# MoE slot path: reciprocal standard deviation on VectorE, two-half softmax, new row-bank schedule, and the rotation tables on GpSimd

A Trainium2 kernel in raw Bass, reviewed for correctness before it was run.

## The reference

~~~python
import numpy as np
import jax
import jax.numpy as jnp
def _softmax(x, axis=-1):
    return jax.nn.softmax(x, axis=axis)
def _gelu(x):
    return jax.nn.gelu(x, approximate=True)
def _silu(x):
    return jax.nn.silu(x)
def _sigmoid(x):
    return jax.nn.sigmoid(x)
def _layernorm(x, axis=-1, eps=1e-05):
    m = jnp.mean(x, axis=axis, keepdims=True)
    v = jnp.var(x, axis=axis, keepdims=True)
    return (x - m) / jnp.sqrt(v + eps)
def _scatter_add(tgt, idx, src, axis=0):
    return tgt.at[idx].add(src)
def _segment_sum(src, seg, n):
    return jax.ops.segment_sum(src, seg, n)
kernel_name = 'mk_macaron_d1_jaxref_r8_5de910'
def setup_inputs(seed: int=0):
    np.random.seed(seed)
    _w = jnp.asarray
    def _L0_attn_setup():
        import jax, jax.numpy as jnp
        import numpy as np
        BATCH, SEQ, D_MODEL, STATE_DIM = (8, 256, 128, 128)
        def _cayley_circulant_eigenvalues(a_params, n):
            half_n = n // 2
            a_full = jnp.zeros((n,), dtype=a_params.dtype)
            a_full = a_full.at[1:half_n].set(a_params[:half_n - 1])
            a_full = a_full.at[half_n + 1:].set(-a_params[:half_n - 1][::-1])
            omega = jnp.fft.fft(a_full).imag
            w2 = omega * omega
            denom = 1.0 + w2
            return ((1.0 - w2) / denom + 1j * (-2.0 * omega / denom)).astype(jnp.complex64)
        key = jax.random.key(seed)
        k1, k2, k3, k4 = jax.random.split(key, 4)
        u = jax.random.normal(k1, (BATCH, SEQ, D_MODEL), dtype=jnp.float32)
        a_params = jax.random.normal(k2, (STATE_DIM // 2,), dtype=jnp.float32) * 0.1
        B_w = jax.random.normal(k3, (STATE_DIM, D_MODEL), dtype=jnp.float32) / np.sqrt(D_MODEL).astype(np.float32)
        C_w = jax.random.normal(k4, (D_MODEL, STATE_DIM), dtype=jnp.float32) / np.sqrt(STATE_DIM).astype(np.float32)
        D = jnp.zeros((D_MODEL,), dtype=jnp.float32)
        return {'u': u, 'a_params': a_params, 'B_w': B_w, 'C_w': C_w, 'D': D}
    _L0_attn_in = _L0_attn_setup()
    def _L0_ffn_setup():
        import jax, jax.numpy as jnp
        import numpy as np
        B, S, D = (4, 256, 128)
        E = 8
        F = 512
        T = B * S
        CAP = 160
        key = jax.random.key(seed)
        k1, k2, k3, k4 = jax.random.split(key, 4)
        inputs = jax.random.normal(k1, (B, S, D), dtype=jnp.float32)
        gate_w = jax.random.normal(k2, (D, E), dtype=jnp.float32) / np.sqrt(D)
        w1 = jax.random.normal(k3, (E, D, F), dtype=jnp.float32) / np.sqrt(D)
        w2 = jax.random.normal(k4, (E, F, D), dtype=jnp.float32) / np.sqrt(F)
        return {'inputs': inputs, 'gate_w': gate_w, 'w1': w1, 'w2': w2}
    _L0_ffn_in = _L0_ffn_setup()
    _d = {'L0_attn_u': _L0_attn_in['u'], 'L0_attn_a_params': _L0_attn_in['a_params'], 'L0_attn_B_w': _L0_attn_in['B_w'], 'L0_attn_C_w': _L0_attn_in['C_w'], 'L0_attn_D': _L0_attn_in['D'], 'L0_ffn_gate_w': _L0_ffn_in['gate_w'], 'L0_ffn_w1': _L0_ffn_in['w1'], 'L0_ffn_w2': _L0_ffn_in['w2']}
    _x0 = _d['L0_attn_u']
    _d['L0_attn_u'] = jax.random.normal(jax.random.fold_in(jax.random.key(seed), 1), (8, 512, 128), dtype=_x0.dtype)
    del _x0
    return _d
def reference(L0_attn_u, L0_attn_a_params, L0_attn_B_w, L0_attn_C_w, L0_attn_D, L0_ffn_gate_w, L0_ffn_w1, L0_ffn_w2):
    def _L0_attn_ref(u, a_params, B_w, C_w, D):
        import jax, jax.numpy as jnp
        import numpy as np
        BATCH, SEQ, D_MODEL, STATE_DIM = (8, 256, 128, 128)
        def _cayley_circulant_eigenvalues(a_params, n):
            half_n = n // 2
            a_full = jnp.zeros((n,), dtype=a_params.dtype)
            a_full = a_full.at[1:half_n].set(a_params[:half_n - 1])
            a_full = a_full.at[half_n + 1:].set(-a_params[:half_n - 1][::-1])
            omega = jnp.fft.fft(a_full).imag
            w2 = omega * omega
            denom = 1.0 + w2
            return ((1.0 - w2) / denom + 1j * (-2.0 * omega / denom)).astype(jnp.complex64)
        n = B_w.shape[0]
        lambdas = _cayley_circulant_eigenvalues(a_params, n)
        Bu = jnp.einsum('bsd,nd->bsn', u, B_w)
        def step(h, bu_t):
            Wh = jnp.fft.ifft(lambdas * jnp.fft.fft(h.astype(jnp.float32))).real.astype(h.dtype)
            h_new = Wh + bu_t
            return (h_new, h_new)
        h0 = jnp.zeros((u.shape[0], n), dtype=u.dtype)
        _, hs = jax.lax.scan(step, h0, jnp.swapaxes(Bu, 0, 1))
        y = jnp.einsum('sbn,dn->bsd', hs, C_w) + D * u
        return y
    def _L0_ffn_ref(inputs, gate_w, w1, w2):
        import jax, jax.numpy as jnp
        import numpy as np
        B, S, D = (4, 256, 128)
        E = 8
        F = 512
        T = B * S
        CAP = 160
        tokens = inputs.reshape(-1, D)
        logits = tokens @ gate_w
        probs = jax.nn.softmax(logits, axis=-1)
        expert_idx = jnp.argmax(probs, axis=-1)
        mask1 = jax.nn.one_hot(expert_idx, E, dtype=tokens.dtype)
        pos = (jnp.cumsum(mask1, axis=0) - 1.0).astype(jnp.int32)
        sec_mask = mask1[:, :, None] * jax.nn.one_hot(pos, CAP, dtype=tokens.dtype)
        combine_weights = probs[:, :, None] * sec_mask
        expert_input = jnp.einsum('tec,td->ecd', sec_mask, tokens)
        h = jax.nn.relu(jnp.einsum('ecd,edf->ecf', expert_input, w1))
        expert_output = jnp.einsum('ecf,efd->ecd', h, w2)
        out = jnp.einsum('tec,ecd->td', combine_weights, expert_output)
        return out.reshape(inputs.shape)
    x = L0_attn_u
    x = x + 0.5 * _L0_ffn_ref(_layernorm(x, axis=-1), L0_ffn_gate_w, L0_ffn_w1, L0_ffn_w2)
    x = x + _L0_attn_ref(_layernorm(x, axis=-1), L0_attn_a_params, L0_attn_B_w, L0_attn_C_w, L0_attn_D)
    x = x + 0.5 * _L0_ffn_ref(_layernorm(x, axis=-1), L0_ffn_gate_w, L0_ffn_w1, L0_ffn_w2)
    return x
_drawn_inputs = setup_inputs
def setup_inputs(seed=0):
    import zlib
    import numpy as np
    out = dict(_drawn_inputs(seed))
    spreads = {'L0_attn_D': (0.0, 0.8)}
    factors = {}
    for name, (base, spread) in spreads.items():
        noise = np.random.default_rng([zlib.crc32(name.encode()), seed]).standard_normal(out[name].shape)
        drawn = base * np.exp(spread * noise) if base else spread * noise
        out[name] = jnp.asarray(drawn.astype(out[name].dtype))
    for name, factor in factors.items():
        out[name] = (out[name] * factor).astype(out[name].dtype)
    return out
~~~

## The kernel before

This version passed the check below.

Parts that the change does not touch are left out, as marked.

~~~python
import concourse.bass as bass
from concourse import mybir
from contextlib import ExitStack
def macaron_moe_ssm_kernel(nc, x_in, x_turned, x_spaced, a_params, b_w, c_w, c_w_turned, d_skip, gate_w, w1, w2,
                           const_center, const_first, const_early, const_late, out):
    F32, F16, BF16, I16, I32, U32 = (mybir.dt.float32, mybir.dt.float16, mybir.dt.bfloat16, mybir.dt.int16,
                                     mybir.dt.int32, mybir.dt.uint32)
    ALU, ACT, AX = mybir.AluOpType, mybir.ActivationFunctionType, mybir.AxisListType.X
    NB, SEQ, D = x_in.shape
    E, _, F = w1.shape
    P = 128
    T = NB * SEQ
    TB = SEQ // P
    NG = SEQ // TB
    PITCH = D + E
    ROW = D + 2
    NT = T // P
    CAP = 160
    SLOTS = E * CAP
    NS = SLOTS // P
    FC = F // P
    HC = FC // 2
    Q = 32
    SW = 64
    NSTRIP = SLOTS // SW
    PIECES = [[(0, NB)], [(0, 3), (3, 6), (6, NB)]]
    TURNED = [(0, 4), (4, NB)]
    HALF = NT // 2
    ROUTE_FROM = PIECES[1][0][1]
    RATED = [(0, 1), (1, 3), (3, 5), (5, NB)]
    RANKS = [2, 6]
    AHEAD = 4
    W1_BANK = [0, 1, 0, 1, 0, 1, 3, 3]
    SKIP = 2.0 * T
    EPS = 1e-5
    ctx = ExitStack()
    with ctx:
        def sb(name, shape, dt=F32):
            return ctx.enter_context(nc.sbuf_tensor(name, shape, dt))
        def sem(name):
            return ctx.enter_context(nc.semaphore(name))
        pair = [ctx.enter_context(nc.psum_tensor(f"pair{i}", [P, 1024], F32)) for i in range(4)]
# ... lines 43 to 103 left out
        tok_high = sb("tok_high", [SW, NSTRIP])
        tok = sb("tok", [P, NS], U32)
        xg = sb("xg", [P, NS, D])
        xcT = sb("xcT", [P, SLOTS])
        gstat = sb("gstat", [P, NS, 6])
        gmv = sb("gmv", [P, NS, 2])
        gsd = sb("gsd", [P, NS])
        table_load = sb("table_load", [P, 2])
        grs = sb("grs", [P, NS])
        lg = sb("lg", [P, NS, E])
        lgx = sb("lgx", [P, NS])
        pe_ = sb("prob_e", [P, NS, E])
        psm = sb("prob_sum", [P, NS])
        prc = sb("prob_rc", [P, NS])
        gscale = sb("gscale", [P, NS])
        hT = sb("hT", [P, 2, FC, CAP])
        eoT = sb("eoT", [P, SLOTS])
        xnew = sb("xnew", [P, NS, ROW])
        om = sb("om", [P, 4])
        c1 = sb("c1", [P, TB + 1])
        s1 = sb("s1", [P, TB + 1])
        ct = sb("ct", [P, NG + 1])
        st = sb("st", [P, NG + 1])
        tmp = sb("tmp", [P, 2, NG // 2])
        xj = sb("xj", [P, TB, D])
        xj_part = sb("xj_part", [P, TB, D])
        vt = sb("vt", [P, TB, P])
        gg = sb("gg", [P, 2, PITCH])
        gt_part = sb("gt_part", [P, TB, PITCH])
        gt = sb("gt", [P, TB, PITCH])
        eye_gate = sb("eye_gate", [P, PITCH])
        tab = sb("tab", [P, E + TB * PITCH])
        tab0 = sb("tab0", [P, PITCH + E])
# ... lines 137 to 152 left out
        x1_dram = nc.dram_tensor("x1_scratch", [T, ROW], F32, kind="Internal").ap()
        x_rows = x_in.rearrange("b s d -> (b s) d")
        out_rows = out.rearrange("b s d -> (b s) d")
        def tiles(rows, b):
            return rows[b * SEQ:(b + 1) * SEQ, :].rearrange("(p c) d -> p c d", c=TB)
        warm_set, eps_set, place_set, d_center = sem("warm_set"), sem("eps_set"), sem("place_set"), sem("d_center")
        d_first, d_early, d_late, d_gate, d_par, d_bw, d_cw, d_cwT, d_dsk = (
            sem(f"d_{n}") for n in ("first", "early", "late", "gate", "par", "bw", "cw", "cwT", "dsk"))
        d_w1 = [sem(f"d_w1_{i}") for i in range(E // 2)]
        d_w2 = [sem(f"d_w2_{i}") for i in range(2)]
        d_xt = [sem(f"d_xt{q}") for q in range(NB // 2)]
        d_x1 = [sem(f"d_x1_{b}") for b in range(NB)]
        d_x = [sem(f"d_x_{b}") for b in range(NB)]
        d_fill = sem("d_fill")
        d_gather = [sem(f"d_gather{j}") for j in range(NS)]
        d_scatter = sem("d_scatter")
        d_out = sem("d_out")
        pool_set, pool_chain, dve_chain, rev_set = sem("pool_set"), sem("pool_chain"), sem("dve_chain"), sem("rev_set")
        gate_ps, gate_sb, omega_ps = sem("gate_ps"), sem("gate_sb"), sem("omega_ps")
        cg_ps, cg_sb, bh_ps, x0_sb, gh_ps, gg_sb = (sem(n) for n in ("cg_ps", "cg_sb", "bh_ps", "x0_sb", "gh_ps",
                                                                      "gg_sb"))
        xj_r, vt_ps, vt_sb, k_ps, k_sb, k0_sb, gate_parts, out_table = (
            sem(n) for n in ("xj_r", "vt_ps", "vt_sb", "k_ps", "k_sb", "k0_sb", "gate_parts", "out_table"))
        logits = sem("logits")
        lgT_ps, lgT_sb = sem("lgT_ps"), sem("lgT_sb")
        def piece(n, k):
            return n * len(PIECES[0]) + k
        def hot_parts(n, k):
            t0, t1 = (b * TB for b in PIECES[n][k])
            return [(t0, (t0 + t1) // 2), ((t0 + t1) // 2, t1)] if n == 0 else [(t0, t1)]
        def parts_before(n, k):
            return sum(len(hot_parts(m, j)) for m in range(2) for j in range(len(PIECES[m])) if (m, j) < (n, k))
        marked, ranked, rank_read, hot, placed, indexed = (sem(n) for n in ("marked", "ranked", "rank_read", "hot",
                                                                            "placed", "indexed"))
        w1c_ps, w1c_sb = sem("w1c_ps"), sem("w1c_sb")
        rated, slotT_ps, slotT_sb, slot_logits = (sem(n) for n in ("rated", "slotT_ps", "slotT_sb", "slot_logits"))
        gsd_r, lg_r, pe_r = (sem(n) for n in ("gsd_r", "lg_r", "pe_r"))
        h_ps, h_sb, eo_ps, eo_sb, row_ps, row_sb = (sem(n) for n in ("h_ps", "h_sb", "eo_ps", "eo_sb", "row_ps",
                                                                     "row_sb"))
        xvar, u_first, ssd_r, snb_r, u_r = (sem(n) for n in ("xvar", "u_first", "ssd_r", "snb_r", "u_r"))
        uT_ps, uT_sb, v_ps, va_r, z_r = (sem(n) for n in ("uT_ps", "uT_sb", "v_ps", "va_r", "z_r"))
        zs_r, state_r, lag_ps, y_ps, y_read, x2_r = (sem(n) for n in ("zs_r", "state_r", "lag_ps", "y_ps", "y_read",
                                                                      "x2_r"))
        def y_pair(b):
            return pair[b % 2][:, :].rearrange("p (h c) -> p h c", h=2)
        def y_of(b):
            return y_pair(b)[:, :, E:E + 2 * PITCH].rearrange("p h (r c) -> p h r c", c=PITCH)
        def u_gates(b):
            both = pair[b % 2][:, :].rearrange("p (h c) -> p h c", h=2)
            return both[:, :, 0:2 * PITCH + 2 * E].rearrange("p h (k c) -> p h k c", c=E)[:, :, 0::2 * PITCH // E + 1, :]
        def experts_before(j):
            return -(-(j + 1) * P // CAP)
        def tiles_before(e):
            return -(-(e + 1) * CAP // P)
        def steps(text):
            return [(word[0], int(word[1])) for word in text.split()]
        pe_steps = steps("i0 x1 c6 i1 x2 c7 u0 i2 d0 i3 u1 i4 l0 l1 u2 i5 d1 i6 i7 l2 l3 l4 l5 u3 i8 d2 i9 l6 l7 l8 l9 "
                         "u4 o0 o1 d3 u5 o2 o3 d4 o4 u6 o5 d5 u7 o6 d6 o7 d7 o8 o9")
        dve_steps = steps("s0 i0 s1 i1 s2 i2 s3 i3 s4 i4 d0 s5 i5 s6 i6 s7 i7 i8 d1 i9 d2 l0 f0 o0 p0 o1 d3 p1 "
                          "o2 p2 o3 d4 p3 o4 p4 o5 d5 o6 d6 o7 d7 o8 o9 p5 p6")
        act_steps = steps("i0 c6 i1 c7 u0 i2 i3 u1 i4 u2 i5 i6 i7 u3 i8 i9 g0 e0 u4 u5 u6 u7")
        block = ctx.enter_context(nc.Block())
        @block.sync
        def _(sp):
            sp.dma_start(center[:, :], const_center).then_inc(d_center, 16)
            for q in range(NB // 2):
                two = slice(q * 2 * SEQ, (q + 1) * 2 * SEQ)
                sp.dma_start(xt[:, two], x_turned[:, two]).then_inc(d_xt[q], 16)
            sp.dma_start(ce[:, :], const_early).then_inc(d_early, 16)
            for i in range(E // 2):
                h = slice(2 * i, 2 * i + 2)
                sp.dma_start(w1s[:, h, :], w1[h].rearrange("e d f -> d e f")).then_inc(d_w1[i], 16)
            sp.dma_start(bw[:, :], b_w).then_inc(d_bw, 16)
# ... lines 226 to 230 left out
            for b in range(NB):
                sp.dma_start(x1[:, b * TB:(b + 1) * TB, :], tiles(x_spaced, b)).then_inc(d_x[b], 16)
            for b in range(NB):
                sp.wait_ge(xvar, b + 1)
                sp.dma_start(tiles(x1_dram, b), x1[:, b * TB:(b + 1) * TB, :]).then_inc(d_fill, 16)
            sp.wait_ge(d_fill, 16 * NB)
            sp.wait_ge(d_scatter, 16 * NS)
            for b in range(NB):
                sp.dma_start(x1[:, b * TB:(b + 1) * TB, :], tiles(x1_dram, b)).then_inc(d_x1[b], 16)
            for b in range(NB):
                sp.wait_ge(x2_r, b + 1)
                sp.dma_start(tiles(out_rows, b), x2[:, b * TB:(b + 1) * TB, :]).then_inc(d_out, 16)
            sp.wait_ge(d_out, 16 * NB)
            sp.wait_ge(d_scatter, 16 * NS * 2)
        @block.gpsimd
        def _(pool):
            links = [0]
            def link(ins):
                links[0] += 1
                ins.then_inc(pool_chain, 1)
                pool.wait_ge(pool_chain, links[0])
            nc.gpsimd.memset(eps[:, :], EPS).then_inc(eps_set, 1)
            for n in range(2):
                for mask in restart[n]:
                    link(nc.gpsimd.memset(mask[:, :, :], 1.0))
                    nc.gpsimd.memset(mask[:, :, 0:1], 0.0)
            pool.wait_ge(d_first, 16)
            nc.gpsimd.tensor_copy(rev_bf[:, :], rev).then_inc(rev_set, 1)
            nc.gpsimd.tensor_copy(ident_bf[:, :], ident)
            pool.wait_ge(d_early, 16)
            nc.gpsimd.tensor_copy(before_bf[:, :], before_p)
            nc.gpsimd.tensor_copy(after_bf[:, :], after_p).then_inc(pool_set, 1)
            nc.gpsimd.tensor_copy(strip_no[:, :, :], iota_strip.unsqueeze(2).broadcast_to([P, NSTRIP, NT]))
            nc.gpsimd.tensor_copy(token_half[:, :], token_code).then_inc(pool_set, 1)
            nc.gpsimd.memset(xg[:, :, :], 0.0).then_inc(pool_set, 1)
            pool.wait_ge(gate_sb, 1)
            nc.gpsimd.tensor_copy(eye_gate[:, 0:D], ident)
            nc.gpsimd.tensor_copy(eye_gate[:, D:PITCH], gate_c[:, 0:E])
            nc.gpsimd.tensor_copy(tab[:, 0:E], gate_c[:, 0:E])
            nc.gpsimd.tensor_copy(tab0[:, PITCH:PITCH + E], gate_c[:, 0:E]).then_inc(gate_parts, 1)
            def gather(n):
                pool.wait_ge(indexed, n + 1)
                pool.wait_ge(pool_set, 3)
                if n == 1:
                    pool.wait_ge(d_out, 16 * NB)
                    pool.wait_ge(row_sb, NS)
                for j in range(NS):
                    pool.indirect_dma_start(xg[:, j, :], None, (x_rows, out_rows)[n],
                                            bass.IndirectOffsetOnAxis(ap=tok[:, j:j + 1], axis=0),
                                            bounds_check=T - 1, oob_is_err=False).then_inc(d_gather[j], 16)
            def scatter(n):
                if n == 0:
                    pool.wait_ge(d_fill, 16 * NB)
                for j in range(NS):
                    pool.wait_ge(row_sb, n * NS + j + 1)
                    pool.indirect_dma_start((x1_dram, out_rows)[n],
                                            bass.IndirectOffsetOnAxis(ap=tok[:, j:j + 1], axis=0),
                                            xnew[:, j, 0:(ROW, D)[n]], None,
                                            bounds_check=T - 1, oob_is_err=False).then_inc(d_scatter, 16)
            gather(0)
            scatter(0)
            gather(1)
            scatter(1)
        @block.scalar
        def _(act):
            act.dma_start(gate[:, :], gate_w).then_inc(d_gate, 16)
            act.dma_start(par[:, :], a_params.rearrange("(n o) -> n o", o=1)).then_inc(d_par, 16)
            act.dma_start(cf[:, :], const_first).then_inc(d_first, 16)
            act.dma_start(dsk[:, :], d_skip.rearrange("(n o) -> n o", o=1)).then_inc(d_dsk, 16)
            act.wait_ge(eps_set, 1)
            nc.scalar.activation(table_load[:, 0:1], eps[:, 0:1], ACT.Sqrt)
            for k, (b0, b1) in enumerate(TURNED):
                rows = (b1 - b0) * Q
                act.wait_ge(lgT_ps, k + 1)
                nc.scalar.copy(lgT[0:rows, k, :], bank[2 + k][0:rows, :]).then_inc(lgT_sb, 1)
            act.wait_ge(d_early, 16)
            nc.scalar.copy(place_no[:, :, :], iota_place.unsqueeze(2).broadcast_to([P, SW, NT])).then_inc(place_set, 1)
            def copy_w1(e):
                act.wait_ge(w1c_ps, e + 1)
                nc.scalar.copy(w1s[:, e, :], bank[W1_BANK[e]][:, :]).then_inc(w1c_sb, 1)
            for e in range(AHEAD):
                copy_w1(e)
            act.wait_ge(cg_ps, 1)
            nc.scalar.copy(cwT[:, D:D + E], bank[4][:, 0:E]).then_inc(cg_sb, 1)
            act.wait_ge(bh_ps, 1)
            nc.scalar.copy(xj[:, 0, :], bank[6][:, 0:D]).then_inc(x0_sb, 1)
            act.wait_ge(gh_ps, 1)
            nc.scalar.copy(gg[:, :, :], bank[4][:, 0:2 * PITCH].rearrange("p (k c) -> p k c", k=2)).then_inc(gg_sb, 1)
            for e in range(AHEAD, E - 2):
                copy_w1(e)
            def slots(n):
                def slot_in(j):
                    act.wait_ge(slotT_ps, n * NS + j + 1)
                    nc.scalar.copy(xcT[:, j * P:(j + 1) * P],
                                   bank[j % 2][:, 0:P]).then_inc(slotT_sb, 1)
                def relu(e):
                    for half in range(2):
                        act.wait_ge(h_ps, n * 2 * E + 2 * e + half + 1)
                        if e >= 2:
                            act.wait_ge(eo_ps, n * E + e - 1)
                        nc.scalar.activation(hT[:, e % 2, half * HC:(half + 1) * HC, :],
                                             bank[4 + half][:, 0:HC * CAP]
                                             .rearrange("p (c s) -> p c s", c=HC), ACT.Relu).then_inc(h_sb, 1)
                for kind, i in act_steps:
                    if kind == "i":
                        slot_in(i)
                    elif kind == "c":
                        if n == 0:
                            copy_w1(i)
                    elif kind == "g":
                        act.wait_ge(rated, n * NS + NS)
                        nc.scalar.activation(gsd[:, :], gmv[:, :, 1], ACT.Sqrt, bias=eps[:, 0:1]).then_inc(gsd_r, 1)
                        nc.scalar.activation(table_load[:, 1:2], eps[:, 0:1], ACT.Exp)
                    elif kind == "e":
                        act.wait_ge(lg_r, n + 1)
                        nc.scalar.activation(pe_[:, :, :], lg[:, :, :], ACT.Exp).then_inc(pe_r, 1)
                    else:
                        relu(i)
            slots(0)
            act.wait_ge(vt_ps, 1)
            nc.scalar.copy(vt[:, :, :], bank[5][:, :].rearrange("p (j f) -> p j f", j=TB)).then_inc(vt_sb, 1)
            act.wait_ge(k_ps, 1)
            nc.scalar.copy(tab[:, E + PITCH:E + 2 * PITCH], bank[4][:, PITCH:2 * PITCH])
            nc.scalar.copy(tab[:, E + 2 * PITCH:E + 4 * PITCH], bank[6][:, 0:2 * PITCH]).then_inc(k_sb, 1)
            def copy_uT(b):
                act.wait_ge(uT_ps, b + 1)
                if b >= 2:
                    act.wait_ge(lag_ps, b - 1)
                nc.scalar.copy(uT[:, b % 2, :], bank[4][:, :]).then_inc(uT_sb, 1)
            def deviation(k):
                b0, b1 = RATED[k]
                for b in range(b0, b1):
                    act.wait_ge(d_x1[b], 16)
                nc.scalar.activation(ssd[:, b0:b1, :].rearrange("p b c -> p (b c)"), x1[:, b0 * TB:b1 * TB, D + 1],
                                     ACT.Sqrt, bias=eps[:, 0:1]).then_inc(ssd_r, 1)
            def normalise(b):
                act.wait_ge(snb_r, 1 + max(k for k in range(len(RATED)) if RATED[k][0] <= b))
                if b >= 3:
                    act.wait_ge(uT_ps, b - 2)
                for c in range(TB if b else TB // 2):
                    ins = nc.scalar.activation(u[:, b % 3, c, :], x1[:, b * TB + c, 0:D], ACT.Identity,
                                               bias=snb[:, b, c:c + 1], scale=srs[:, b, c:c + 1])
                ins.then_inc(u_r, 1)
            def copy_gates(b):
                act.wait_ge(y_ps, b + 1)
                if b < NB - 1:
                    act.wait_ge(x2_r, b + 1)
                nc.scalar.copy(lgu[:, b * TB:(b + 1) * TB, :].rearrange("p (h r) e -> p h r e", h=2), u_gates(b))
                nc.scalar.copy(lgy[:, b * TB:(b + 1) * TB, :].rearrange("p (h r) e -> p h r e", h=2),
# ... lines 380 to 385 left out
            for i in range(NB):
                if i + 1 < NB:
                    copy_uT(i + 1)
                if i + 2 < NB:
                    normalise(i + 2)
                if i >= 1:
                    copy_gates(i - 1)
                if i % 2 == 0 and i // 2 + 2 < len(RATED):
                    deviation(i // 2 + 2)
            copy_gates(NB - 1)
            slots(1)
        @block.vector
        def _(dve):
            links = [0]
            def link(ins):
                links[0] += 1
                ins.then_inc(dve_chain, 1)
                dve.wait_ge(dve_chain, links[0])
            V = nc.vector
            V.memset(ones_bf[:, :], 1.0)
# ... lines 406 to 408 left out
            V.tensor_copy(gate_c[:, 0:E], bank[5][:, 0:E]).then_inc(gate_sb, 1)
            def powers(c, s, first, last):
                for level in range(first, last):
                    m = 1 << level
                    V.tensor_scalar(tmp[:, 0, 0:m], s[:, 1:m + 1], s[:, m:m + 1], None, ALU.mult)
                    link(V.tensor_scalar(tmp[:, 1, 0:m], c[:, 1:m + 1], s[:, m:m + 1], None, ALU.mult))
                    V.scalar_tensor_tensor(c[:, m + 1:2 * m + 1], c[:, 1:m + 1], c[:, m:m + 1], tmp[:, 0, 0:m],
                                           ALU.mult, ALU.subtract)
                    link(V.scalar_tensor_tensor(s[:, m + 1:2 * m + 1], s[:, 1:m + 1], c[:, m:m + 1],
                                                tmp[:, 1, 0:m], ALU.mult, ALU.add))
            def eigenvalues():
                dve.wait_ge(omega_ps, 1)
                link(V.tensor_copy(om[:, 0:1], bank[5][:, E:E + 1]))
                link(V.tensor_tensor(om[:, 1:2], om[:, 0:1], om[:, 0:1], ALU.mult))
                link(V.tensor_scalar(om[:, 2:3], om[:, 1:2], 1.0, None, ALU.add))
                link(V.reciprocal(om[:, 3:4], om[:, 2:3]))
                link(V.tensor_scalar(om[:, 2:3], om[:, 1:2], -1.0, 1.0, ALU.mult, ALU.add))
                V.tensor_tensor(c1[:, 1:2], om[:, 2:3], om[:, 3:4], ALU.mult)
                link(V.scalar_tensor_tensor(s1[:, 1:2], om[:, 0:1], -2.0, om[:, 3:4], ALU.mult, ALU.mult))
                V.memset(ct[:, 0:1], 1.0)
                V.memset(st[:, 0:1], 0.0)
                powers(c1, s1, 0, 2)
                V.tensor_copy(ct[:, 1:2], c1[:, TB:TB + 1])
                V.tensor_copy(st[0:P // 2, 1:2], s1[0:P // 2, TB:TB + 1])
                link(V.tensor_scalar(st[P // 2:P, 1:2], s1[P // 2:P, TB:TB + 1], -1.0, None, ALU.mult))
            def lagged_inputs():
                dve.wait_ge(x0_sb, 1)
                for k in range(1, TB):
                    ins = V.tensor_scalar(xj_part[:, k, :], bank[6][:, D:2 * D], s1[:, k:k + 1], None, ALU.mult)
                link(ins)
                for k in range(1, TB):
                    ins = V.scalar_tensor_tensor(xj[:, k, :], bank[6][:, 0:D], c1[:, k:k + 1], xj_part[:, k, :],
                                                 ALU.mult, ALU.subtract)
                ins.then_inc(xj_r, 1)
            def outward_tables():
# ... lines 444 to 446 left out
                link(V.scalar_tensor_tensor(tab[:, E:E + PITCH], eye_gate[:, :], dsk[:, 0:1], bank[4][:, 0:PITCH],
                                            ALU.mult, ALU.add))
                V.tensor_copy(tab0[:, 0:PITCH], tab[:, E:E + PITCH]).then_inc(k0_sb, 1)
                dve.wait_ge(gg_sb, 1)
# ... lines 451 to 475 left out
            def mark(n, k, parts=(True, True)):
                b0, b1 = PIECES[n][k]
                if n == 0:
                    for g, (g0, g1_) in enumerate(TURNED):
                        dve.wait_ge(logits, 1 + g)
                        nb = g1_ - g0
                        turned = bank[2 + g][:, 0:TB * nb * Q].rearrange("p (c b q) -> p b c q", b=nb, q=Q)
# ... lines 483 to 500 left out
            def count_up(n, k):
                V.tensor_tensor_scan(counted[n][k][:, :, :].rearrange("p e t -> p (e t)"),
                                     restart[n][k][:, :, :].rearrange("p e t -> p (e t)"),
                                     chosen[n][k][:, :, :].rearrange("p e t -> p (e t)"), 0.0,
                                     ALU.mult, ALU.add).then_inc(marked, 1)
            def make_hot(n, k, parts=(True, True)):
                b0, b1 = PIECES[n][k]
# ... lines 508 to 536 left out
            def index(n):
# ... lines 538 to 547 left out
                for r in range(P // SW):
                    ins = V.scalar_tensor_tensor(tok[r * SW:(r + 1) * SW, :], tok_high[:, r::P // SW], float(HALF * P),
                                                 tok_low[:, r::P // SW], ALU.mult, ALU.add)
                ins.then_inc(indexed, 1)
            def slots(n):
                def slot_in(j):
                    dve.wait_ge(d_gather[j], 16 * (n + 1))
                    link(V.bn_stats(gstat[:, j, :], xg[:, j, :]))
                    V.bn_aggr(gmv[:, j, :], gstat[:, j, :]).then_inc(rated, 1)
                def rate_x(b):
                    dve.wait_ge(d_x[b], 16)
                    for c in range(TB):
                        ins = V.bn_stats(sstat[:, b % 2, c, :], x1[:, b * TB + c, 0:D])
                    link(ins)
                    for c in range(TB):
                        ins = V.bn_aggr(x1[:, b * TB + c, D:ROW], sstat[:, b % 2, c, :])
                    ins.then_inc(xvar, 1)
                def half_prob():
                    dve.wait_ge(gsd_r, n + 1)
                    link(V.reciprocal(grs[:, :], gsd[:, :]))
                    dve.wait_ge(slot_logits, n + 1)
                    link(V.tensor_tensor(lg[:, :, :], bank[2][:, 0:NS * E].rearrange("p (t e) -> p t e", e=E),
                                         grs[:, :].unsqueeze(2).broadcast_to([P, NS, E]), ALU.mult))
                    link(V.reduce_max(lgx[:, :], lg[:, :, :], axis=AX))
                    V.tensor_tensor(lg[:, :, :], lg[:, :, :], lgx[:, :].unsqueeze(2).broadcast_to([P, NS, E]),
                                    ALU.subtract).then_inc(lg_r, 1)
                def half_prob_end():
                    dve.wait_ge(pe_r, n + 1)
                    link(V.reduce_sum(psm[:, :], pe_[:, :, :], axis=AX))
                    link(V.reciprocal(prc[:, :], psm[:, :]))
                    link(V.scalar_tensor_tensor(gscale[:, :], grs[:, :], 0.5, prc[:, :], ALU.mult, ALU.mult))
                for kind, i in dve_steps:
                    if kind == "i":
                        slot_in(i)
                    elif kind == "s":
                        if n == 0:
                            rate_x(i)
                    elif kind == "l":
                        half_prob()
                    elif kind == "d":
                        dve.wait_ge(eo_ps, n * E + i + 1)
                        V.tensor_copy(eoT[:, i * CAP:(i + 1) * CAP], bank[6 + i % 2][:, 0:CAP]).then_inc(eo_sb, 1)
                    elif kind == "f":
                        half_prob_end()
                    elif kind == "p":
                        if n == 0:
                            powers(ct, st, i, i + 1)
                            if i + 1 == NG.bit_length() - 1:
                                V.memset(z[:, 0:1], 0.0)
                    else:
                        dve.wait_ge(row_ps, n * NS + i + 1)
                        ins = V.scalar_tensor_tensor(xnew[:, i, 0:D], bank[2 + i % 2][:, 0:P],
                                                     gscale[:, i:i + 1], xg[:, i, :], ALU.mult, ALU.add)
                        if n == 0:
                            link(ins)
                            link(V.bn_stats(nstat[:, i, :], xnew[:, i, 0:D]))
                            ins = V.bn_aggr(xnew[:, i, D:ROW], nstat[:, i, :])
                        ins.then_inc(row_sb, 1)
            V.memset(c1[:, 0:1], 1.0)
            V.memset(s1[:, 0:1], 0.0)
            eigenvalues()
            dve.wait_ge(rev_set, 1)
            mark(0, 0)
            make_hot(0, 0)
            index(0)
            lagged_inputs()
            slots(0)
            outward_tables()
            def shift(k):
                b0, b1 = RATED[k]
                dve.wait_ge(ssd_r, k + 1)
                link(V.reciprocal(srs[:, b0:b1, :], ssd[:, b0:b1, :]))
                V.scalar_tensor_tensor(snb[:, b0:b1, :].rearrange("p b c -> p (b c)"),
                                       x1[:, b0 * TB:b1 * TB, D], -1.0,
                                       srs[:, b0:b1, :].rearrange("p b c -> p (b c)"),
                                       ALU.mult, ALU.mult).then_inc(snb_r, 1)
            def first_tiles():
                dve.wait_ge(snb_r, 1)
                for c in range(TB // 2, TB):
                    ins = V.tensor_scalar(u[:, 0, c, :], x1[:, c, 0:D], srs[:, 0, c:c + 1], snb[:, 0, c:c + 1],
                                          ALU.mult, ALU.add)
                ins.then_inc(u_first, 1)
            def halves():
                for h in range(2):
                    yield (slice((1 - h) * P // 2, (2 - h) * P // 2), slice(h * P // 2, (h + 1) * P // 2))
            def turn_back(b):
                dve.wait_ge(v_ps, b + 1)
# ... lines 635 to 638 left out
            def carry(b):
                dve.wait_ge(va_r, b + 1)
                V.tensor_tensor_scan(z[:, 1:NG + 1], va[:, :], vb[:, :], 0.0, ALU.add, ALU.subtract).then_inc(z_r, 1)
                dve.wait_ge(z_r, b + 1)
                for src, dst in halves():
                    V.tensor_tensor(zs[dst, :], z[src, 0:NG], st[src, 0:NG], ALU.mult)
                V.tensor_tensor(zc[:, :], z[:, 0:NG], ct[:, 0:NG], ALU.mult).then_inc(zs_r, 1)
            def turn_forth(b):
                dve.wait_ge(zs_r, b + 1)
                if b >= 2:
                    dve.wait_ge(y_ps, b - 1)
                V.tensor_tensor(state[:, b % 2, :], zc[:, :], zs[:, :], ALU.add).then_inc(state_r, 1)
            def add_back(b):
                dve.wait_ge(y_ps, b + 1)
                if b == NB - 1:
                    dve.wait_ge(y_read, NB)
                V.tensor_tensor(x2[:, b * TB:(b + 1) * TB, :].rearrange("p (h r) d -> p h r d", h=2), y_of(b)[:, :, :, 0:D],
                                x1[:, b * TB:(b + 1) * TB, 0:D].rearrange("p (h r) d -> p h r d", h=2),
                                ALU.add).then_inc(x2_r, 1)
            dve.wait_ge(d_x1[0], 16)
            shift(0)
# ... lines 660 to 689 left out
        def _(pe):
            M = nc.tensor.matmul
# ... lines 692 to 711 left out
            def turn_logits(k):
                rows = (TURNED[k][1] - TURNED[k][0]) * Q
                pe.wait_ge(lgT_sb, k + 1)
                for c in range(TB):
                    ins = nc.tensor.transpose(bank[2 + k][:, c * rows:(c + 1) * rows],
                                              lgT[0:rows, k, :].rearrange("q (p c) -> q c p", c=TB)[:, c, :],
                                              ident[0:rows, 0:rows])
                ins.then_inc(logits, 1)
            def center_w1(e0, e1):
                for e in range(e0, e1):
                    if e % 2 == 0:
# ... lines 723 to 754 left out
            def slots(n):
                for kind, i in pe_steps:
                    if kind == "x":
                        if n == 1:
                            keep_warm(i)
                    elif kind == "c":
                        if n == 0:
                            center_w1(i, i + 1)
                    elif kind == "i":
                        pe.wait_ge(d_gather[i], 16 * (n + 1))
                        if i >= 2:
                            pe.wait_ge(slotT_sb, n * NS + i - 1)
                        elif n == 0:
                            pe.wait_ge(w1c_sb, E - 3 + i)
                        nc.tensor.transpose(bank[i % 2][:, 0:P], xg[:, i, :], ident)\
                            .then_inc(slotT_ps, 1)
                    elif kind == "l":
                        pe.wait_ge(slotT_sb, n * NS + i + 1)
                        pe.wait_ge(indexed, n + 1)
                        ins = M(bank[2][:, i * E:(i + 1) * E], xcT[:, i * P:(i + 1) * P], gate_c[:, 0:E],
                                start=True, stop=True)
                        if i == NS - 1:
                            ins.then_inc(slot_logits, 1)
                    elif kind == "u":
                        pe.wait_ge(slotT_sb, n * NS + tiles_before(i))
                        for half in range(2):
                            if i >= 1:
                                pe.wait_ge(h_sb, n * 2 * E + 2 * (i - 1) + half + 1)
                            for c in range(HC):
                                ch = half * HC + c
                                ins = M(bank[4 + half][:, c * CAP:(c + 1) * CAP],
                                        w1s[:, i, ch * P:(ch + 1) * P], xcT[:, i * CAP:(i + 1) * CAP],
                                        start=True, stop=True)
                            ins.then_inc(h_ps, 1)
                    elif kind == "d":
                        if n == 0 and i % (E // 2) == 0:
                            pe.wait_ge(d_w2[i // (E // 2)], 16 * (E // 2))
                        pe.wait_ge(h_sb, n * 2 * E + 2 * i + 2)
                        if i >= 2:
                            pe.wait_ge(eo_sb, n * E + i - 1)
                        for c in range(FC):
                            ins = M(bank[6 + i % 2][:, 0:CAP], w2s[:, i, c, :], hT[:, i % 2, c, :],
                                    start=(c == 0), stop=(c == FC - 1))
                        ins.then_inc(eo_ps, 1)
                    else:
                        pe.wait_ge(eo_sb, n * E + min(E, experts_before(i)))
                        if i == 0:
                            pe.wait_ge(lg_r, n + 1)
                        if i == 1 and n == 0:
                            pe.wait_ge(w1c_sb, E)
                        if i >= 2:
                            pe.wait_ge(row_sb, n * NS + i - 1)
                        nc.tensor.transpose(bank[2 + i % 2][:, 0:P], eoT[:, i * P:(i + 1) * P], ident)\
                            .then_inc(row_ps, 1)
            omega()
            gate_turned(0)
            turn_logits(0)
            gate_turned(1)
            turn_logits(1)
            center_w1(0, 2)
            pe.wait_ge(pool_set, 1)
            rank(0, 0)
# ... lines 817 to 881 left out
            ins.then_inc(k_ps, 1)
            pe.wait_ge(row_sb, NS)
            keep_warm(13, 0)
            pe.wait_ge(vt_sb, 1)
# ... lines 886 to 909 left out
def shape_constants(np, P, E, SW, NSTRIP, NT):
# ... lines 911 to 916 left out
    TB = 4
# ... lines 918 to 920 left out
    first = np.concatenate([eye, sines, np.tile(E - np.arange(E), (P, 1))], axis=1)
    early = np.concatenate([
        (n[:, None] < n[None, :]).astype(float), (n[:, None] > n[None, :]).astype(float),
        np.tile(np.arange(SW), (P, 1)), np.tile(np.arange(NSTRIP), (P, 1)), token_code], axis=1)
# ... lines 925 to 934 left out
def kernel(**inputs):
# ... lines 936 to 950 left out
    args = [nc.dram_tensor(n, a.shape, mybir.dt.from_np(a.dtype), kind="ExternalInput").ap()
            for n, a in arrays.items()]
    out = nc.dram_tensor("out", shape, mybir.dt.float32, kind="ExternalOutput").ap()
# ... lines 954 to 957 left out
~~~

## The change

The change shortens the critical path of the expert stage. The slot reciprocal standard deviation is computed on VectorE by a bit-shift guess and three Newton steps, so ScalarE keeps its Exp table through the slots. The gate softmax runs in two halves of five slot tiles, so the first output rows can be combined before the last tiles have been gathered, with `ROW_BANK` keeping early rows out of the logits' bank. The doubling that builds `ct` and `st` moves to GpSimd, where it runs before the gathers.

~~~diff
--- before.py
+++ after.py
@@ -25,12 +25,14 @@
     NSTRIP = SLOTS // SW
     PIECES = [[(0, NB)], [(0, 3), (3, 6), (6, NB)]]
     TURNED = [(0, 4), (4, NB)]
     HALF = NT // 2
+    HS = NS // 2
     ROUTE_FROM = PIECES[1][0][1]
     RATED = [(0, 1), (1, 3), (3, 5), (5, NB)]
     RANKS = [2, 6]
     AHEAD = 4
+    ROW_BANK = [3, 3, 3, 3, 2, 3, 2, 3, 2, 3]
     W1_BANK = [0, 1, 0, 1, 0, 1, 3, 3]
     SKIP = 2.0 * T
     EPS = 1e-5
     ctx = ExitStack()
@@ -109,8 +111,10 @@
         gmv = sb("gmv", [P, NS, 2])
         gsd = sb("gsd", [P, NS])
         table_load = sb("table_load", [P, 2])
         grs = sb("grs", [P, NS])
+        grs_part = sb("grs_part", [P, NS])
+        grs_bits = sb("grs_bits", [P, NS], I32)
         lg = sb("lg", [P, NS, E])
         lgx = sb("lgx", [P, NS])
         pe_ = sb("prob_e", [P, NS, E])
         psm = sb("prob_sum", [P, NS])
@@ -121,11 +125,12 @@
         xnew = sb("xnew", [P, NS, ROW])
         om = sb("om", [P, 4])
         c1 = sb("c1", [P, TB + 1])
         s1 = sb("s1", [P, TB + 1])
-        ct = sb("ct", [P, NG + 1])
-        st = sb("st", [P, NG + 1])
-        tmp = sb("tmp", [P, 2, NG // 2])
+        turns = sb("turns", [P, 2, NG + 1])
+        ct, st = turns[:, 0, :], turns[:, 1, :]
+        tmp = sb("tmp", [P, 2, TB // 2])
+        turn_part = sb("turn_part", [P, 2, 2, NG // 2])
         xj = sb("xj", [P, TB, D])
         xj_part = sb("xj_part", [P, TB, D])
         vt = sb("vt", [P, TB, P])
         gg = sb("gg", [P, 2, PITCH])
@@ -172,9 +177,9 @@
         cg_ps, cg_sb, bh_ps, x0_sb, gh_ps, gg_sb = (sem(n) for n in ("cg_ps", "cg_sb", "bh_ps", "x0_sb", "gh_ps",
                                                                       "gg_sb"))
         xj_r, vt_ps, vt_sb, k_ps, k_sb, k0_sb, gate_parts, out_table = (
             sem(n) for n in ("xj_r", "vt_ps", "vt_sb", "k_ps", "k_sb", "k0_sb", "gate_parts", "out_table"))
-        logits = sem("logits")
+        logits, turn_r, turns_r = sem("logits"), sem("turn_r"), sem("turns_r")
         lgT_ps, lgT_sb = sem("lgT_ps"), sem("lgT_sb")
         def piece(n, k):
             return n * len(PIECES[0]) + k
         def hot_parts(n, k):
@@ -185,9 +190,9 @@
         marked, ranked, rank_read, hot, placed, indexed = (sem(n) for n in ("marked", "ranked", "rank_read", "hot",
                                                                             "placed", "indexed"))
         w1c_ps, w1c_sb = sem("w1c_ps"), sem("w1c_sb")
         rated, slotT_ps, slotT_sb, slot_logits = (sem(n) for n in ("rated", "slotT_ps", "slotT_sb", "slot_logits"))
-        gsd_r, lg_r, pe_r = (sem(n) for n in ("gsd_r", "lg_r", "pe_r"))
+        lg_r, pe_r = (sem(n) for n in ("lg_r", "pe_r"))
         h_ps, h_sb, eo_ps, eo_sb, row_ps, row_sb = (sem(n) for n in ("h_ps", "h_sb", "eo_ps", "eo_sb", "row_ps",
                                                                      "row_sb"))
         xvar, u_first, ssd_r, snb_r, u_r = (sem(n) for n in ("xvar", "u_first", "ssd_r", "snb_r", "u_r"))
         uT_ps, uT_sb, v_ps, va_r, z_r = (sem(n) for n in ("uT_ps", "uT_sb", "v_ps", "va_r", "z_r"))
@@ -205,13 +210,13 @@
         def tiles_before(e):
             return -(-(e + 1) * CAP // P)
         def steps(text):
             return [(word[0], int(word[1])) for word in text.split()]
-        pe_steps = steps("i0 x1 c6 i1 x2 c7 u0 i2 d0 i3 u1 i4 l0 l1 u2 i5 d1 i6 i7 l2 l3 l4 l5 u3 i8 d2 i9 l6 l7 l8 l9 "
-                         "u4 o0 o1 d3 u5 o2 o3 d4 o4 u6 o5 d5 u7 o6 d6 o7 d7 o8 o9")
-        dve_steps = steps("s0 i0 s1 i1 s2 i2 s3 i3 s4 i4 d0 s5 i5 s6 i6 s7 i7 i8 d1 i9 d2 l0 f0 o0 p0 o1 d3 p1 "
-                          "o2 p2 o3 d4 p3 o4 p4 o5 d5 o6 d6 o7 d7 o8 o9 p5 p6")
-        act_steps = steps("i0 c6 i1 c7 u0 i2 i3 u1 i4 u2 i5 i6 i7 u3 i8 i9 g0 e0 u4 u5 u6 u7")
+        pe_steps = steps("i0 x1 c6 i1 x2 c7 u0 i2 d0 i3 u1 i4 l0 l1 u2 l2 l3 l4 i5 d1 o0 i6 i7 u3 o1 i8 d2 i9 "
+                         "l5 l6 l7 l8 l9 u4 o2 d3 u5 o3 d4 o4 u6 o5 d5 u7 o6 d6 o7 d7 o8 o9")
+        dve_steps = steps("s0 i0 s1 i1 s2 i2 s3 i3 i4 r0 d0 l0 s4 i5 f0 i6 s5 d1 o0 i7 s6 i8 s7 i9 r1 o1 d2 l1 f1 "
+                          "o2 d3 o3 d4 o4 o5 d5 o6 d6 o7 d7 o8 o9")
+        act_steps = steps("i0 c6 i1 c7 u0 i2 i3 u1 i4 u2 i5 i6 e0 i7 u3 i8 i9 u4 e1 u5 u6 u7")
         block = ctx.enter_context(nc.Block())
         @block.sync
         def _(sp):
             sp.dma_start(center[:, :], const_center).then_inc(d_center, 16)
@@ -267,8 +272,18 @@
             nc.gpsimd.tensor_copy(eye_gate[:, 0:D], ident)
             nc.gpsimd.tensor_copy(eye_gate[:, D:PITCH], gate_c[:, 0:E])
             nc.gpsimd.tensor_copy(tab[:, 0:E], gate_c[:, 0:E])
             nc.gpsimd.tensor_copy(tab0[:, PITCH:PITCH + E], gate_c[:, 0:E]).then_inc(gate_parts, 1)
+            pool.wait_ge(turn_r, 1)
+            G = nc.gpsimd
+            for level in range(NG.bit_length() - 1):
+                m = 1 << level
+                G.tensor_scalar(turn_part[:, 0, :, 0:m], turns[:, :, 1:m + 1], st[:, m:m + 1], None, ALU.mult)
+                link(G.tensor_scalar(turn_part[:, 1, :, 0:m], turns[:, :, 1:m + 1], ct[:, m:m + 1], None, ALU.mult))
+                G.tensor_tensor(ct[:, m + 1:2 * m + 1], turn_part[:, 1, 0, 0:m], turn_part[:, 0, 1, 0:m], ALU.subtract)
+                link(G.tensor_tensor(st[:, m + 1:2 * m + 1], turn_part[:, 1, 1, 0:m], turn_part[:, 0, 0, 0:m],
+                                     ALU.add))
+            G.memset(z[:, 0:1], 0.0).then_inc(turns_r, 1)
             def gather(n):
                 pool.wait_ge(indexed, n + 1)
                 pool.wait_ge(pool_set, 3)
                 if n == 1:
@@ -297,9 +312,9 @@
             act.dma_start(par[:, :], a_params.rearrange("(n o) -> n o", o=1)).then_inc(d_par, 16)
             act.dma_start(cf[:, :], const_first).then_inc(d_first, 16)
             act.dma_start(dsk[:, :], d_skip.rearrange("(n o) -> n o", o=1)).then_inc(d_dsk, 16)
             act.wait_ge(eps_set, 1)
-            nc.scalar.activation(table_load[:, 0:1], eps[:, 0:1], ACT.Sqrt)
+            nc.scalar.activation(table_load[:, 0:1], eps[:, 0:1], ACT.Exp)
             for k, (b0, b1) in enumerate(TURNED):
                 rows = (b1 - b0) * Q
                 act.wait_ge(lgT_ps, k + 1)
                 nc.scalar.copy(lgT[0:rows, k, :], bank[2 + k][0:rows, :]).then_inc(lgT_sb, 1)
@@ -336,18 +351,16 @@
                         slot_in(i)
                     elif kind == "c":
                         if n == 0:
                             copy_w1(i)
-                    elif kind == "g":
-                        act.wait_ge(rated, n * NS + NS)
-                        nc.scalar.activation(gsd[:, :], gmv[:, :, 1], ACT.Sqrt, bias=eps[:, 0:1]).then_inc(gsd_r, 1)
-                        nc.scalar.activation(table_load[:, 1:2], eps[:, 0:1], ACT.Exp)
                     elif kind == "e":
-                        act.wait_ge(lg_r, n + 1)
-                        nc.scalar.activation(pe_[:, :, :], lg[:, :, :], ACT.Exp).then_inc(pe_r, 1)
+                        js = slice(i * HS, (i + 1) * HS)
+                        act.wait_ge(lg_r, 2 * n + i + 1)
+                        nc.scalar.activation(pe_[:, js, :], lg[:, js, :], ACT.Exp).then_inc(pe_r, 1)
                     else:
                         relu(i)
             slots(0)
+            nc.scalar.activation(table_load[:, 1:2], eps[:, 0:1], ACT.Sqrt)
             act.wait_ge(vt_ps, 1)
             nc.scalar.copy(vt[:, :, :], bank[5][:, :].rearrange("p (j f) -> p j f", j=TB)).then_inc(vt_sb, 1)
             act.wait_ge(k_ps, 1)
             nc.scalar.copy(tab[:, E + PITCH:E + 2 * PITCH], bank[4][:, PITCH:2 * PITCH])
@@ -392,8 +405,9 @@
                     copy_gates(i - 1)
                 if i % 2 == 0 and i // 2 + 2 < len(RATED):
                     deviation(i // 2 + 2)
             copy_gates(NB - 1)
+            nc.scalar.activation(table_load[:, 0:1], eps[:, 0:1], ACT.Exp)
             slots(1)
         @block.vector
         def _(dve):
             links = [0]
@@ -429,9 +443,9 @@
                 V.memset(st[:, 0:1], 0.0)
                 powers(c1, s1, 0, 2)
                 V.tensor_copy(ct[:, 1:2], c1[:, TB:TB + 1])
                 V.tensor_copy(st[0:P // 2, 1:2], s1[0:P // 2, TB:TB + 1])
-                link(V.tensor_scalar(st[P // 2:P, 1:2], s1[P // 2:P, TB:TB + 1], -1.0, None, ALU.mult))
+                V.tensor_scalar(st[P // 2:P, 1:2], s1[P // 2:P, TB:TB + 1], -1.0, None, ALU.mult).then_inc(turn_r, 1)
             def lagged_inputs():
                 dve.wait_ge(x0_sb, 1)
                 for k in range(1, TB):
                     ins = V.tensor_scalar(xj_part[:, k, :], bank[6][:, D:2 * D], s1[:, k:k + 1], None, ALU.mult)
@@ -561,43 +575,51 @@
                     link(ins)
                     for c in range(TB):
                         ins = V.bn_aggr(x1[:, b * TB + c, D:ROW], sstat[:, b % 2, c, :])
                     ins.then_inc(xvar, 1)
-                def half_prob():
-                    dve.wait_ge(gsd_r, n + 1)
-                    link(V.reciprocal(grs[:, :], gsd[:, :]))
-                    dve.wait_ge(slot_logits, n + 1)
-                    link(V.tensor_tensor(lg[:, :, :], bank[2][:, 0:NS * E].rearrange("p (t e) -> p t e", e=E),
-                                         grs[:, :].unsqueeze(2).broadcast_to([P, NS, E]), ALU.mult))
-                    link(V.reduce_max(lgx[:, :], lg[:, :, :], axis=AX))
-                    V.tensor_tensor(lg[:, :, :], lg[:, :, :], lgx[:, :].unsqueeze(2).broadcast_to([P, NS, E]),
+                def rsqrt(i):
+                    js = slice(i * HS, (i + 1) * HS)
+                    y, v, a = grs[:, js], gsd[:, js], grs_part[:, js]
+                    link(V.tensor_scalar(v, gmv[:, js, 1], EPS, None, ALU.add))
+                    link(V.tensor_scalar(grs_bits[:, js], v.bitcast(I32), 1, None, ALU.logical_shift_right))
+                    link(V.tensor_scalar(y.bitcast(I32), grs_bits[:, js], -1.0, float(0x5f3759df), ALU.mult, ALU.add))
+                    for _ in range(3):
+                        link(V.tensor_tensor(a, y, y, ALU.mult))
+                        link(V.scalar_tensor_tensor(a, a, -0.5, v, ALU.mult, ALU.mult))
+                        link(V.scalar_tensor_tensor(y, a, 1.5, y, ALU.add, ALU.mult))
+                def half_prob(i):
+                    js = slice(i * HS, (i + 1) * HS)
+                    dve.wait_ge(slot_logits, 2 * n + i + 1)
+                    link(V.tensor_tensor(lg[:, js, :], bank[2][:, i * HS * E:(i + 1) * HS * E]
+                                         .rearrange("p (t e) -> p t e", e=E),
+                                         grs[:, js].unsqueeze(2).broadcast_to([P, HS, E]), ALU.mult))
+                    link(V.reduce_max(lgx[:, js], lg[:, js, :], axis=AX))
+                    V.tensor_tensor(lg[:, js, :], lg[:, js, :], lgx[:, js].unsqueeze(2).broadcast_to([P, HS, E]),
                                     ALU.subtract).then_inc(lg_r, 1)
-                def half_prob_end():
-                    dve.wait_ge(pe_r, n + 1)
-                    link(V.reduce_sum(psm[:, :], pe_[:, :, :], axis=AX))
-                    link(V.reciprocal(prc[:, :], psm[:, :]))
-                    link(V.scalar_tensor_tensor(gscale[:, :], grs[:, :], 0.5, prc[:, :], ALU.mult, ALU.mult))
+                def half_prob_end(i):
+                    js = slice(i * HS, (i + 1) * HS)
+                    dve.wait_ge(pe_r, 2 * n + i + 1)
+                    link(V.reduce_sum(psm[:, js], pe_[:, js, :], axis=AX))
+                    link(V.reciprocal(prc[:, js], psm[:, js]))
+                    link(V.scalar_tensor_tensor(gscale[:, js], grs[:, js], 0.5, prc[:, js], ALU.mult, ALU.mult))
                 for kind, i in dve_steps:
                     if kind == "i":
                         slot_in(i)
                     elif kind == "s":
                         if n == 0:
                             rate_x(i)
+                    elif kind == "r":
+                        rsqrt(i)
                     elif kind == "l":
-                        half_prob()
+                        half_prob(i)
                     elif kind == "d":
                         dve.wait_ge(eo_ps, n * E + i + 1)
                         V.tensor_copy(eoT[:, i * CAP:(i + 1) * CAP], bank[6 + i % 2][:, 0:CAP]).then_inc(eo_sb, 1)
                     elif kind == "f":
-                        half_prob_end()
-                    elif kind == "p":
-                        if n == 0:
-                            powers(ct, st, i, i + 1)
-                            if i + 1 == NG.bit_length() - 1:
-                                V.memset(z[:, 0:1], 0.0)
+                        half_prob_end(i)
                     else:
                         dve.wait_ge(row_ps, n * NS + i + 1)
-                        ins = V.scalar_tensor_tensor(xnew[:, i, 0:D], bank[2 + i % 2][:, 0:P],
+                        ins = V.scalar_tensor_tensor(xnew[:, i, 0:D], bank[ROW_BANK[i]][:, 0:P],
                                                      gscale[:, i:i + 1], xg[:, i, :], ALU.mult, ALU.add)
                         if n == 0:
                             link(ins)
                             link(V.bn_stats(nstat[:, i, :], xnew[:, i, 0:D]))
@@ -611,8 +633,9 @@
             make_hot(0, 0)
             index(0)
             lagged_inputs()
             slots(0)
+            dve.wait_ge(turns_r, 1)
             outward_tables()
             def shift(k):
                 b0, b1 = RATED[k]
                 dve.wait_ge(ssd_r, k + 1)
@@ -772,9 +795,9 @@
                         pe.wait_ge(slotT_sb, n * NS + i + 1)
                         pe.wait_ge(indexed, n + 1)
                         ins = M(bank[2][:, i * E:(i + 1) * E], xcT[:, i * P:(i + 1) * P], gate_c[:, 0:E],
                                 start=True, stop=True)
-                        if i == NS - 1:
+                        if i % HS == HS - 1:
                             ins.then_inc(slot_logits, 1)
                     elif kind == "u":
                         pe.wait_ge(slotT_sb, n * NS + tiles_before(i))
                         for half in range(2):
@@ -797,15 +820,15 @@
                                     start=(c == 0), stop=(c == FC - 1))
                         ins.then_inc(eo_ps, 1)
                     else:
                         pe.wait_ge(eo_sb, n * E + min(E, experts_before(i)))
-                        if i == 0:
-                            pe.wait_ge(lg_r, n + 1)
-                        if i == 1 and n == 0:
+                        if i == 0 and n == 0:
                             pe.wait_ge(w1c_sb, E)
-                        if i >= 2:
-                            pe.wait_ge(row_sb, n * NS + i - 1)
-                        nc.tensor.transpose(bank[2 + i % 2][:, 0:P], eoT[:, i * P:(i + 1) * P], ident)\
+                        if ROW_BANK[i] == 2:
+                            pe.wait_ge(lg_r, 2 * n + 2)
+                        if ROW_BANK[i] in ROW_BANK[0:i]:
+                            pe.wait_ge(row_sb, n * NS + max(j for j in range(i) if ROW_BANK[j] == ROW_BANK[i]) + 1)
+                        nc.tensor.transpose(bank[ROW_BANK[i]][:, 0:P], eoT[:, i * P:(i + 1) * P], ident)\
                             .then_inc(row_ps, 1)
             omega()
             gate_turned(0)
             turn_logits(0)
~~~

## The check

The check is the build for the chip, then a run in the instruction-level simulator with its race detector on. The run must end, and the outputs must be finite and agree with the reference within bounds. The ways it can end:

A. it passes
B. a data race: two accesses to the same memory (SBUF, PSUM or DRAM) that nothing orders, a PSUM bank conflict among them
C. a semaphore race: a wait that different increments can meet, or an increment or clear that is not ordered with a wait and can change what the wait sees
D. deadlock or hang: instructions wait on each other for ever, whether the build finds the cycle, the simulator stops, or the run times out
E. NaN or inf turns up in an output or on the way
F. wrong values: finite, but they differ from the reference by more than the check allows
G. a read of memory that was never written or still holds another tile's data, or an access out of bounds
H. the build refuses the kernel: no space, an operand or instruction that the hardware rules do not allow, or a check of the builder such as low-precision accumulation
I. the chip stops the program with an error

## The review, before the run

**Slot statistics (least trust).** `slot_in(j)` ends with `V.bn_aggr(gmv[:, j, :], gstat[:, j, :]).then_inc(rated, 1)`. Only the `bn_stats` before it is linked.

The old reader was ScalarE, behind `act.wait_ge(rated, n * NS + NS)`. The change deletes that wait, and no visible line now waits on `rated`. The new reader is VectorE itself: `link(V.tensor_scalar(v, gmv[:, js, 1], EPS, None, ALU.add))`. `link` waits after the instruction it wraps, so it does not cover this input.

`dve_steps` has `i3 i4 r0` and `i9 r1`:
- For r0, tiles 0 to 3 are covered. Tile 3's `bn_aggr` precedes tile 4's linked `bn_stats`, whose wait proves it done.
- Tile 4's `bn_aggr` is issued and the very next VectorE instruction reads `gmv[:, 0:5, 1]`. No wait and no other instruction stands between.
- Tile 9 before r1 is the same, and both repeat for n = 1.

The Trainium skill's VectorE page says the drain does not make a same-engine read-after-write safe, and that a small result used by the next op was read stale. The kernel agrees everywhere else. `carry` waits on `z_r` right after its own scan, `first_tiles` waits on `snb_r`, and GpSimd even links a memset before a partial overwrite. This pair is the exception.

**Deadlock.** The three step lists were walked together.
- ScalarE e0 follows i6. PE reaches i6 after o0, which needs only `eo_sb` 1 and `w1c_sb` 8.
- VectorE f0 waits for e0, and e0 waits for l0, which needs PE l4 and ScalarE i4.
- PE o1 needs `row_sb` 1 and `eo_sb` 2, both earlier on VectorE.
- e1 follows u4. PE u4 follows l9, which needs ScalarE i9 and not e1.
- The tail o2 to o9 meets `row_sb` 2, 3, none, 4, 5, 6, 7, 8, each already produced.

No cycle was found.

**Bank 2.** PE l5 to l9 write the bank that VectorE l0 reads. PE o1 precedes l5 and waits for `row_sb` 1; VectorE o0 follows l0, so the read is finished. o4 is the first row in bank 2 and waits `lg_r` at `2 * n + 2`, after the linked read of the second half. Safe.

**Bank 3.** o0 waits `w1c_sb` 8 in the first pass. Later uses wait for the last row that used the same bank. In the second pass, l0's wait on `slotT_sb` puts o0 behind ScalarE's last `copy_gates`. Safe.

**Counts.** `slot_logits`, `lg_r` and `pe_r` each rise twice a pass and are awaited at `2 * n + i + 1`. o0 to o4 use the `gscale` columns of f0; o5 onward follow f1. Safe.

**Rotation tables.** `turn_r` rises on the last VectorE write of column 1. GpSimd links each product pair and each level. Seven levels end at column 128 of 129, and the last m of 64 fits `turn_part`. The signs match the angle-sum formulas. `z[:, 0:1]` is set before `turns_r`, and VectorE waits for that before `outward_tables()`. GpSimd's wait needs only `eigenvalues()`, which comes before `indexed`, so there is no cycle. `tmp` at TB // 2 = 2 suits levels 0 and 1.

**Numerics.** The shift is on raw bits. The subtraction in fp32 rounds the integer by about 64 units, near 1e-5 relative, which three Newton steps remove. Empty slots give a finite result. The Newton steps are all linked, including the last `y` before `half_prob`.

**Build.** The integer immediate of the shift and `bitcast` on a slice are small risks. ScalarE's table changes are harmless.

Chances: A 0.13, B 0.75, C 0.01, D 0.02, E 0.02, F 0.02, G 0.01, H 0.04, I 0.00.

Forecast: B

## The result

The version failed with a data race.

~~~text
RaceCondition: Single-core race (core 0)
READ(gmv) without proper synchronization with prior op WRITE(gmv) which is DVE instruction #104, but this READ is only synchronized with DVE instructions through #103.
Prior Instruction I-797 : DVE BNStatsAggregate wait:S[dve_chain]>=39 out=[dt.float32@gmv_set+8:[[20, 128], [1, 2]]] in=[dt.float32@gstat_set+24:[[60, 128], [1, 6]]]  update:S[rated]++1
Current Instruction I-798 : DVE TensorScalarPtr out=[dt.float32@gsd_set:[[10, 128], [1, 5]]] in=[dt.float32@gmv_set+1:[[20, 128], [2, 5]], 0.00001] op0=AluOpType.add reverse0=False op1=AluOpType.bypass reverse1=False apply_transpose=False is_tensor_scalar_addr=False is_scalar_tensor_tensor=False is_tensor_tensor_scan=False negate_second_output=False  update:S[dve_chain]++1
~~~

## The repair

A later version passed the same check. Against the failing version:

~~~diff
--- before.py
+++ after.py
@@ -573,18 +573,19 @@
                     for c in range(TB):
                         ins = V.bn_stats(sstat[:, b % 2, c, :], x1[:, b * TB + c, 0:D])
                     link(ins)
                     for c in range(TB):
                         ins = V.bn_aggr(x1[:, b * TB + c, D:ROW], sstat[:, b % 2, c, :])
                     ins.then_inc(xvar, 1)
                 def rsqrt(i):
                     js = slice(i * HS, (i + 1) * HS)
                     y, v, a = grs[:, js], gsd[:, js], grs_part[:, js]
+                    dve.wait_ge(rated, n * NS + (i + 1) * HS)
                     link(V.tensor_scalar(v, gmv[:, js, 1], EPS, None, ALU.add))
                     link(V.tensor_scalar(grs_bits[:, js], v.bitcast(I32), 1, None, ALU.logical_shift_right))
                     link(V.tensor_scalar(y.bitcast(I32), grs_bits[:, js], -1.0, float(0x5f3759df), ALU.mult, ALU.add))
                     for _ in range(3):
                         link(V.tensor_tensor(a, y, y, ALU.mult))
                         link(V.scalar_tensor_tensor(a, a, -0.5, v, ALU.mult, ALU.mult))
                         link(V.scalar_tensor_tensor(y, a, 1.5, y, ALU.add, ALU.mult))
                 def half_prob(i):
                     js = slice(i * HS, (i + 1) * HS)
~~~

## Why

The fault is an unordered read-after-write on `gmv`, both sides on VectorE.

**The writer.** `slot_in(j)` links its `bn_stats` but ends with `V.bn_aggr(gmv[:, j, :], gstat[:, j, :]).then_inc(rated, 1)`. That instruction signals `rated`, and nothing in the step waits for it.

**The reader.** `rsqrt(i)` opens with `link(V.tensor_scalar(v, gmv[:, js, 1], EPS, None, ALU.add))`. `link` issues the instruction, adds the increment and only then waits. It protects what follows the `tensor_scalar`, not its own input.

**How they meet.** `dve_steps` has `i3 i4 r0`, so tile 4's `bn_aggr` is followed at once by the read of `gmv[:, 0:5, 1]`. Before the change the reader was ScalarE, behind `act.wait_ge(rated, n * NS + NS)`. The change moved the read to VectorE and deleted that wait.

**The message.**
- The write is `gmv_set+8`. Each tile has two values, so 8 is tile 4.
- The read is `gmv_set+1` with `[2, 5]`: the variance of tiles 0 to 4.
- I-797 carries `wait:S[dve_chain]>=39`, the wait from tile 4's linked `bn_stats`. It proves the instructions before I-797 done, hence "through #103".
- I-798 carries no wait, so #104, the `bn_aggr`, may still be writing.
- Tiles 0 to 3 are covered: each of their `bn_aggr` writes precedes a later linked `bn_stats`.
- The pass is the first. One `slots(0)` makes 8 + 10 + 24 + 4 + 6 + 20 = 72 links (steps s, i, r, l, f, o), so `dve_chain` is past 39 before the second pass.

**The repair.** It is one line, `dve.wait_ge(rated, n * NS + (i + 1) * HS)`, ahead of that read. `rated` rises by one per tile, so the four thresholds are 5, 10, 15 and 20. Each is reached exactly when the last `bn_aggr` of that half has finished. The increments come from VectorE instructions earlier in code order, so the wait cannot deadlock.

This is a cure, not a silencing: the read is now held until the written data is complete. It also covers `i9 r1` and both halves of the second pass. Those have the same adjacency, but only one report is printed, so no message shows them.

The remaining lines of the repair's diff are context. The bank schedule, the split softmax, the GpSimd tables and the Newton steps stand unchanged in the version that passed, so none of them caused this failure.

The evidence does not show which values the unsynchronised read would have returned, nor whether the outputs would have left the bounds.

## On a chip

Probably yes: the Trainium skill's page "VectorE: DVE Perf Modes" reports that the drain between VectorE instructions does not make a same-engine read-after-write safe, with stale data measured on trn2 when no semaphore stood between two consecutive instructions. Here tile 4 or tile 9 could then get a stale variance, and with it wrong logits and a wrong `gscale` for its slots. That page did not measure this `bn_aggr` and `tensor_scalar` pair, and this kernel was not run on a chip.

## The review in hindsight

The review named the cause and the letter. The deciding step was to ask who took over from the deleted ScalarE wait on `rated`, and then to note that `link` "waits after the instruction it wraps, so it does not cover this input". It also separated tiles 0 to 3, proved done by the next tile's linked `bn_stats`, from tile 4, which has no instruction between its write and the read. The tool's offset `gmv_set+8` is that tile.

Comparing with `carry`, which waits on `z_r` right after its own scan, supported the reading that the kernel must order same-engine accesses explicitly.

The areas it cleared (banks 2 and 3, the semaphore counts, the tables on GpSimd, the numerics, the build) all passed once the one wait was added. No real flaw shows.

## What to carry to other kernels

When a consumer moves from another engine to the producer's own engine, its wait on the producer's semaphore must move with it, or another wait that proves the producer done or an explicit drain must stand in its place; program order on VectorE does not replace it. For a helper that issues, increments and then waits, check the input of the first instruction in each chain, because the helper protects only what comes after. In a step list, look at the last producer just before a reader: earlier producers may be covered by later waits while that one is not.
